# A change to a kernel

A Trainium2 kernel in raw Bass. Each change is traced through the code before it is run; then its result is given, and at the end why.

## The inputs

From the reference program:

~~~python
kernel_name = 'mk_seq_postln_d1_jaxref_r4_8657d5'
~~~

The reference program's inputs, by name, type and shape:

~~~text
L0_attn_x: float32 [1, 4096, 512]
L0_attn_w_qkv: float32 [512, 1536]
L0_attn_w_out: float32 [512, 512]
L0_attn_decay_param: float32 [16]
L0_ffn_gate_w: float32 [64, 512]
L0_ffn_gate_up_proj: float32 [64, 512, 384]
L0_ffn_down_proj: float32 [64, 192, 512]
L0_ffn_shared_gate_w: float32 [384, 512]
L0_ffn_shared_up_w: float32 [384, 512]
L0_ffn_shared_down_w: float32 [512, 384]
~~~

## The kernel

This version passes the check below. Parts that the changes do not touch are left out, as marked.

~~~python
from contextlib import ExitStack
import numpy as np
import concourse.bass as bass
from concourse import mybir
F32 = mybir.dt.float32
F32R = mybir.dt.float32r
BF16 = mybir.dt.bfloat16
U32 = mybir.dt.uint32
ALU = mybir.AluOpType
ACT = mybir.ActivationFunctionType
AX = mybir.AxisListType
P = 128
HEADS = 16
TOP_K = 6
CAP = 128
HALF = 32
# ... lines 17 to 20 left out
class Map:
    def __init__(self, nc, start, end):
        self.nc, self.at, self.end = nc, start, end
    def place(self, name, shape, dt=F32):
        size = int(np.prod(shape[1:])) * (2 if dt == BF16 else 4)
        offset = self.at
        self.at += (size + 31) // 32 * 32
        assert self.at <= self.end, (name, self.at, self.end)
# ... lines 29 to 39 stand in the diff
    NT = T // P
    KC = D // P
    SC = SI // P
# ... lines 43 to 55 stand in the diff
    x1_dram = nc.dram_tensor("x1_rows", (T, D + E), F32, kind="Internal").ap()
    x1t_dram = nc.dram_tensor("x1_turned", (NB, P, KC, BT), F32, kind="Internal").ap()
# ... lines 58 to 64 stand in the diff
    minus_half = both.place("minus_half", [P, 1])
    table_sb = both.place("table_sb", [P, E], U32)
    stats = both.place("stats", [P, 6])
    mv = [both.place(f"mv{i}", [P, 2]) for i in range(4)]
    rstd = [both.place(f"rstd{i}", [P, 1]) for i in range(4)]
    shift = [both.place(f"shift{i}", [P, 1]) for i in range(4)]
# ... lines 71 to 79 stand in the diff
    x_stage = [att.place(f"x_stage{i}", [P, BT]) for i in range(2)]
    x_hi = [att.place(f"x_hi{i}", [P, KC, BT], F32R) for i in range(2)]
    x_lo = [att.place(f"x_lo{i}", [P, KC, BT], F32R) for i in range(2)]
# ... lines 83 to 91 left out
    wout_hi = att.place("wout_hi", [P, KC, D], F32R)
    wout_lo = att.place("wout_lo", [P, KC, D], F32R)
    gate_sb = att.place("gate_sb", [P, KC, E])
    before = att.place("before", [P, P], BF16)
# ... lines 96 to 100 left out
    decay = att.place("decay", [P, KC])
    xres = [att.place(f"xres{i}", [P, D]) for i in range(2)]
    state = att.place("state", [P, KC, 2])
    num_at = att.at
    num = [att.place(f"num{i}", [P, BT]) for i in range(KC + 2)]
    att_hi = att.place("att_hi", [P, KC, BT], F32R)
    att_lo = att.place("att_lo", [P, KC, BT], F32R)
# ... lines 108 to 128 left out
    x1_sb = [att.place(f"x1_{i}", [P, D]) for i in range(NJ)]
# ... lines 130 to 154 left out
    hid_lo = over_lo.place("hid_lo", [P, SC, BT], F32R)
# ... lines 156 to 158 left out
    hid_hi = over_hi.place("hid_hi", [P, SC, BT], F32R)
# ... lines 160 to 164 left out
    sd_hi = Map(nc, x_at + half, x_at + 2 * half).place("sd_hi", [P, SC, D], F32R)
    sd_lo = Map(nc, x_at + 3 * half, x_at + 4 * half).place("sd_lo", [P, SC, D], F32R)
    shared_stage = Map(nc, both.at - 2 * 4 * (KC * GU + DN), both.at)
    sg_stage = shared_stage.place("sg_stage", [P, KC, SI])
# ... lines 169 to 178 stand in the diff
    xg = [late.place(f"xg{i}", [P, D + E]) for i in range(NXG - 2)]
    xgt_hi = [late.place(f"xgt_hi{i}", [P, KS, P], F32R) for i in range(2)]
    xgt_lo = [late.place(f"xgt_lo{i}", [P, KS, P], F32R) for i in range(2)]
    eo = [Map(nc, x_at + 2 * half - 4 * D, x_at + 2 * half).place("eo0", [P, D]),
# ... lines 183 to 186 left out
    hid_et = [late.place(f"hid_et{i}", [P, P]) for i in range(2)]
    het_hi = [late.place(f"het_hi{i}", [P, P], F32R) for i in range(2)]
    het_lo = [late.place(f"het_lo{i}", [P, P], F32R) for i in range(2)]
    assert late.at <= kept_from
    late.end = end
# ... lines 192 to 197 stand in the diff
    fin_map = Map(nc, projected_end, projected_end + 8 * 4 * BT)
    fin_sb += [fin_map.place(f"fin{i}", [P, NJ, D]) for i in range(2, 4)]
# ... lines 200 to 205 stand in the diff
    PARTS = (1, 2, 0)
    stage_items = [("qkv", 0, 0), ("x", 2, 0), ("x", 3, 0)]
    stage_items += [("qkv", c, n) for c in range(KC) for n in range(3) if c + n]
# ... lines 209 to 211 left out
    x_staged = {c: m + 1 for m, (kind, c, n) in enumerate(stage_items) if kind == "x"}
# ... lines 213 to 233 left out
    WARM = 26
    LAST = NT - NJ
# ... lines 236 to 242 stand in the diff
    first_units, total = done, EARLY * UNITS + HEAD
    for e in range(NE):
        n = 0
        while done < total and (done - first_units) * NE < (e + 1) * (total - first_units):
# ... lines 247 to 251 left out
    UNITS_LEFT = TAIL * UNITS
    EARLY_AFTER = {**{i: 1 for i in range(8, 14)}, **{i: 1 for i in range(16, 22)}, **{i: 1 for i in range(24, 28)}}
    assert sum(EARLY_AFTER.values()) == len(early)
    fin_order = []
# ... lines 256 to 261 left out
    NFIN = len(fin_order)
    block_order = sorted(range(NB), key=lambda b: fin_no[b, 0])
    fin_place = {b: m for m, b in enumerate(block_order)}
# ... lines 265 to 272 left out
    rows_take = {}
    with ExitStack() as ctx:
        def sem(name):
            return ctx.enter_context(nc.semaphore(name))
        def sems(name, n):
            return [sem(f"{name}{i}") for i in range(n)]
        banks = [ctx.enter_context(nc.psum_tensor(f"bank{i}", [P, 512], F32)) for i in range(8)]
# ... lines 280 to 286 stand in the diff
        x1_out, acc_out, x1t_out, score_out = sems("x1_out", NJ), sems("acc_out", NJ), sems("x1t_out", 2), sems("score_out", 2)
        scattered = sem("scattered")
        position_done, expert_is_done, hot_built, hot_mm, table_done = (
# ... lines 290 to 296 stand in the diff
        norm_done = sem("norm_done")
        EPS_ADDED, ROOTED, SHIFTED = 1, 2, 3
        fin_mean_done, fin_var_done, fin_rstd_done, fin_shift_done = (
            sem("fin_mean_done"), sem("fin_var_done"), sem("fin_rstd_done"), sem("fin_shift_done"))
        stage_hi, x_hi_done, exp_decay, phi_parts = sem("stage_hi"), sem("x_hi_done"), sem("exp_decay"), sem("phi_parts")
        state_done, rden_hi_done, att_hi_done, applied = sem("state_done"), sem("rden_hi_done"), sem("att_hi_done"), sem("applied")
        x1t_done, e_route_done, score_done = sem("x1t_done"), sem("e_route_done"), sem("score_done")
        logits_done, neg_max_done = sem("logits_done"), sem("neg_max_done")
        shared_hi_done, x1t_hi_done, tanh_done, hid_hi_done, rows_copied = (
            sem("shared_hi_done"), sem("x1t_hi_done"), sem("tanh_done"), sem("hid_hi_done"), sem("rows_copied"))
        fin_squared, fin_applied = sem("fin_squared"), sem("fin_applied")
# ... lines 308 to 314 stand in the diff
            sem("phi_q_done"), sem("qk_done"), sem("den_clipped"), sem("rden_done"), sem("rden_part_done"), sem("rden_lo_done"))
        HEAD_NO, LOW_MASK, HEAD_SEND = 1, 2, 3
        lanes_done = sem("lanes_done")
        div_done, att_lo_done, x1_added, stats_done, mv_done = (
            sem("div_done"), sem("att_lo_done"), sem("x1_added"), sem("stats_done"), sem("mv_done"))
        top_done, six_done, any_done, r_sum_done = sem("top_done"), sem("six_done"), sem("any_done"), sem("r_sum_done")
# ... lines 321 to 323 left out
        x1t_lo_done, silu_done, hid_s_done, hid_lo_done, fin_joined, fin_added = (
# ... lines 325 to 327 left out
        k_mm, v_mm, q_mm, heads_mm, send_mm, out_mm = (
            sem("k_mm"), sem("v_mm"), sem("q_mm"), sem("heads_mm"), sem("send_mm"), sem("out_mm"))
        turn_mm, score_mm, before_mm, rest_mm = sem("turn_mm"), sem("score_mm"), sem("before_mm"), sem("rest_mm")
        g_mm, u_mm, down_mm = sem("g_mm"), sem("u_mm"), sem("down_mm")
        xgt_mm, gu_mm, ht_mm, eo_mm = sem("xgt_mm"), sem("gu_mm"), sem("ht_mm"), sem("eo_mm")
        C_IDENT, C_BEFORE, C_SUM, C_LANES, C_HALF, C_TOKEN, C_TABLE, C_ZEROS, C_PADS, C_HOT = 2, 10, 13, 19, 20, 21, 22, 23, 24, 26
        freed = []
# ... lines 335 to 348 left out
        def _(sp):
            def stage_load(m):
                kind, c, n = stage_items[m]
                buf = x1_sb[m % NJ]
# ... lines 353 to 360 stand in the diff
                    sp.dma_start(buf[:, :], w_out[c * P:(c + 1) * P, :]).then_inc(stage_in[m % NJ], 16)
# ... lines 362 to 364 left out
                        stage_load(m + NJ)
# ... lines 366 to 372 stand in the diff
                sp.dma_start(x_stage[n % 2][:, :], src).then_inc(x_in[n % 2], 16)
            def load_xres(b, j):
                i = b * NJ + j
# ... lines 376 to 389 stand in the diff
            def set_sums(b):
# ... lines 391 to 463 left out
            load_xres(NB - 1, 1)
# ... lines 465 to 483 stand in the diff
            store_x1(LAST - 1)
            load_xres(NB - 1, 2)
            store_turned(LAST - 1)
# ... lines 487 to 494 stand in the diff
                store_score(i)
                if i == NT - 2:
                    sp.wait_ge(scattered, 16 * TOP_K * HOT)
# ... lines 498 to 500 left out
                sp.wait_ge(x1t_out[lane], 16 * NT // 2)
# ... lines 502 to 512 stand in the diff
                    sp.wait_ge(fin_out[m % NFA], 16 * NJ // 2 * (m // NFA))
                src = acc_dram[0][b * BT:(b + 1) * BT, :].rearrange("(j p) d -> p j d", p=P)
                sp.dma_start(fin_sb[m % NFA][:, :, :], src).then_inc(fin_in[m % NFA], 16)
            def load_odd(m):
                b = block_order[m]
                if m >= NFB:
                    sp.wait_ge(fin_added, last_fin(m - NFB) + 1)
                src = acc_dram[1][b * BT:(b + 1) * BT, :].rearrange("(j p) d -> p j d", p=P)
# ... lines 521 to 545 left out
        def _(act):
# ... lines 547 to 768 left out
            def split_rows(e):
                act.wait_ge(xgt_mm, e + 1)
                if e >= 2:
# ... lines 772 to 792 stand in the diff
            act.wait_ge(rest_mm, NT)
            act.wait_ge(out_mm, NT)
            act.wait_ge(hot_mm, NT - HOT)
            act.wait_ge(scattered, 16 * TOP_K * HOT)
# ... lines 797 to 810 left out
            for e in range(NE):
                act.wait_ge(gu_mm, e + 1)
                if e:
                    act.wait_ge(hid_e_done, e)
# ... lines 815 to 824 stand in the diff
                act.copy(hid_et[e % 2][:, :], ht_ps[:, 0:P])
# ... lines 826 to 832 stand in the diff
            def fin_rows(n):
                b, j = fin_order[n]
                return fin_sb[fin_place[b] % NFA][:, j, :]
            def square_tile(n):
                i = n % FRING
                act.wait_ge(fin_mean_done, n + 1)
                if n >= 2:
                    act.wait_ge(fin_squared, n - 1)
                act.activation(squares[n % 2][:, :], fin_rows(n), ACT.Square, bias=fin_mean[:, i:i + 1],
                               accum_out=fin_square[:, i:i + 1]).then_inc(fin_squared, 1)
            def apply_tile(n):
                i = n % FRING
                act.wait_ge(fin_shift_done, n + 1)
                act.activation(fin_rows(n), fin_rows(n), ACT.Identity, bias=fin_shift[:, i:i + 1],
                               scale=fin_rstd[:, i:i + 1]).then_inc(fin_applied, 1)
# ... lines 848 to 865 stand in the diff
                kind, c, n = stage_items[m]
                buf = x1_sb[m % NJ]
                dve.wait_ge(stage_hi, m + 1)
                if kind == "qkv":
                    hi = wqkv_hi[:, 3 * c + n, :, :]
                    dve.tensor_tensor(wqkv_lo[:, 3 * c + n, :, :], buf[:, :].rearrange("p (k n) -> p k n", k=KC),
                                      hi.bitcast(F32), ALU.subtract).then_inc(stage_lo, 1)
# ... lines 873 to 886 left out
            def norm(n, buf):
                i = n % len(mv)
                if n:
                    dve.wait_ge(mv_done, n)
                dve.bn_stats(stats[:, :], buf).then_inc(stats_done, 1)
                dve.wait_ge(stats_done, n + 1)
                if n >= len(mv):
                    dve.wait_ge(applied, n - len(mv) + 1)
                dve.bn_aggr(mv[i][:, :], stats[:, :]).then_inc(mv_done, 1)
# ... lines 896 to 915 left out
            def add_x1(i):
                slot = x1_slot(i)
                dve.wait_ge(out_mm, i + 1)
                dve.wait_ge(xres_in[i % 2], 16 * (i // 2 + 1))
                if i >= NJ:
                    dve.wait_ge(turn_mm, i - NJ + 1)
                    dve.wait_ge(x1_out[slot], 16 * (i // NJ))
# ... lines 923 to 929 stand in the diff
                dve.wait_ge(heads_mm, b + 1)
# ... lines 931 to 1014 left out
            def place(i):
                dve.wait_ge(before_mm, i + 1)
                dve.wait_ge(any_done, i + 1)
                if i:
                    dve.wait_ge(nearest_done, i)
                if i > HOT:
                    dve.wait_ge(expert_is_done, i - HOT)
                dve.tensor_tensor(before_end[:, :], any_choice[i % 2][:, :], count_ps[:, 0:E], ALU.mult).then_inc(placed_done, 1)
                dve.wait_ge(placed_done, i + 1)
                if i:
                    dve.wait_ge(slot_done, min(i, HOT))
                if i > HOT:
                    dve.wait_ge(position_done, 2 * (i - HOT - 1) + SCALED)
                dve.max(nearest[:, :], before_end[:, :]).then_inc(nearest_done, 1)
                dve.wait_ge(nearest_done, i + 1)
                if i >= HOT:
                    place_hot(i)
                    return
                dve.tensor_scalar(slot_of[:, i, :], nearest[:, 0:TOP_K], -1.0, float(BIG), ALU.mult, ALU.add).then_inc(slot_done, 1)
# ... lines 1034 to 1068 left out
            def finish_early(n):
# ... lines 1070 to 1077 left out
                dve.wait_ge(fin_in[m % NFA], 16 * (m // NFA + 1))
# ... lines 1079 to 1081 left out
                dve.scalar_tensor_tensor(out=z, in0=odd_sb[m % NFB][:, j, :], scalar=1.0, in1=z, op0=ALU.mult, op1=ALU.add,
# ... lines 1083 to 1095 stand in the diff
                unit_at[0] += 1
                if part < 2 * SC:
                    c = part // 2
                    n = SC * b + c
                    ps = proj_ps[(unit_take(b) + part) % 3]
                    if part % 2 == 0 and b == 0:
                        dve.wait_ge(tanh_done, n + 1)
                        if n:
                            dve.wait_ge(hid_s_done, n)
                        dve.scalar_tensor_tensor(out=silu_s[:, :], in0=tanh_s[:, :], scalar=1.0, in1=ps[:, :],
                                                 op0=ALU.add, op1=ALU.mult).then_inc(silu_done, 1)
                    elif part % 2:
                        dve.wait_ge(u_mm, n + 1)
                        dve.wait_ge(silu_done, n + 1)
                        if n:
                            dve.wait_ge(hid_hi_done, n)
                            dve.wait_ge(hid_lo_done, n)
                        dve.scalar_tensor_tensor(out=hid_s[:, :], in0=silu_s[:, :], scalar=1.0 if b else 0.5, in1=ps[:, :],
                                                 op0=ALU.mult, op1=ALU.mult).then_inc(hid_s_done, 1)
                        dve.wait_ge(hid_hi_done, n + 1)
                        if b:
                            dve.wait_ge(down_mm, NJ * b)
                        dve.tensor_tensor(hid_lo[:, c, :], hid_s[:, :], hid_hi[:, c, :].bitcast(F32), ALU.subtract).then_inc(hid_lo_done, 1)
                elif part == 2 * SC and b < EARLY:
                    split_x1t(b + 1)
# ... lines 1121 to 1125 left out
            def step(it, c):
# ... lines 1127 to 1151 left out
                dve.wait_ge(phi_k_done, s + 1)
                if s:
# ... lines 1154 to 1160 stand in the diff
                dve.wait_ge(v_mm, s + 1)
                dve.wait_ge(phi_k_done, s + 1)
                if s:
                    dve.wait_ge(run_kv_done, s)
                dve.tensor_tensor(kv[:, :], phi_k[:, :], proj_ps[1][:, :], ALU.mult).then_inc(kv_done, 1)
# ... lines 1166 to 1200 left out
                if tile is not None:
                    top(tile)
# ... lines 1203 to 1216 stand in the diff
                    if (it, c) == (NB - 1, 2):
                        split_x1t(0)
# ... lines 1219 to 1258 left out
            def split_rows(e):
                dve.wait_ge(xgt_hi_done, e + 1)
                if e >= 2:
                    dve.wait_ge(gu_mm, e - 1)
                dve.tensor_tensor(xgt_lo[e % 2][:, :, :], xg_ps[:, 0:KS * P].rearrange("p (k s) -> p k s", k=KS),
# ... lines 1264 to 1274 stand in the diff
                dve.wait_ge(het_hi_done, e + 1)
                if e >= 2:
                    dve.wait_ge(eo_mm, e - 1)
                dve.tensor_tensor(het_lo[e % 2][:, :], ht_ps[:, P:2 * P], het_hi[e % 2][:, :].bitcast(F32),
                                  ALU.subtract).then_inc(het_lo_done, 1)
# ... lines 1280 to 1317 left out
            added = 0
            for i in range(HEAD, UNITS_LEFT):
                unit()
                if i % UNITS >= 2 * SC:
                    finish_pair(added)
                    added += 2
                if i % UNITS == 2 * SC and EARLY + i // UNITS + 1 < NB:
                    split_x1t(EARLY + i // UNITS + 1)
# ... lines 1326 to 1335 stand in the diff
            per_chunk = P // HW
# ... lines 1337 to 1381 left out
            def norm(n):
                i = n % len(mv)
                pool.wait_ge(mv_done, n + 1)
                if n >= len(mv):
                    pool.wait_ge(applied, n - len(mv) + 1)
                pool.tensor_scalar(rstd[i][:, :], mv[i][:, 1:2], EPS_NORM, None, ALU.add).then_inc(norm_done, 1)
                pool.wait_ge(norm_done, 3 * n + EPS_ADDED)
                pool.tensor_tensor(rstd[i][:, :], rstd[i][:, :], minus_half[:, :], ALU.pow).then_inc(norm_done, 1)
                pool.wait_ge(norm_done, 3 * n + ROOTED)
                pool.tensor_scalar(shift[i][:, :], mv[i][:, 0:1], rstd[i][:, 0:1], -1.0, ALU.mult, ALU.mult).then_inc(norm_done, 1)
            def mix(it, c, at):
# ... lines 1393 to 1403 stand in the diff
            def step(it, c):
                before_tile = tile_of(it, c - 1)
                mix(it, c, 0)
# ... lines 1407 to 1414 left out
                    step(it, c)
# ... lines 1416 to 1427 stand in the diff
                pool.indirect_dma_start(
                    xg[e % NXG][:, :], None, x1_dram, bass.IndirectOffsetOnAxis(table_sb[:, e:e + 1], 0),
                    bounds_check=T - 1, oob_is_err=False).then_inc(xg_in[e % NXG], 16)
# ... lines 1431 to 1458 left out
            def mean_of(n):
                i = n % FRING
                pool.wait_ge(fin_added, n + 1)
                pool.tensor_scalar(fin_mean[:, i:i + 1], fin_sum[:, i:i + 1], -1.0 / D, None, ALU.mult).then_inc(fin_mean_done, 1)
            def rstd_of(n):
                i = n % FRING
                at = slice(i, i + 1)
                pool.wait_ge(fin_squared, n + 1)
                pool.tensor_scalar(fin_rstd[:, at], fin_square[:, at], 1.0 / D, EPS_NORM, ALU.mult, ALU.add).then_inc(fin_var_done, 1)
                pool.wait_ge(fin_var_done, n + 1)
# ... lines 1469 to 1480 stand in the diff
                pool.tensor_scalar(rstd[i][:, :], mv[i][:, 1:2], EPS_NORM, None, ALU.add).then_inc(norm_done, 1)
# ... lines 1482 to 1484 left out
        def _(pe):
            def chain(out_ap, products, first=True, final=True):
                for i, (a, b) in enumerate(products):
                    mm = pe.matmul(out_ap, a, b, start=first and i == 0, stop=final and i == len(products) - 1)
                return mm
            def project(s, it, c, n, done):
                take = 3 * s + n
                i = 3 * c + n
                pe.wait_ge(stage_lo, qkv_staged[c, n])
                if take >= 3:
# ... lines 1495 to 1501 stand in the diff
                                                             x_lo[it % 2][:, k, :]), first=k == 0, final=k == KC - 1)
                mm.then_inc(done, 1)
            def spread(b, part):
# ... lines 1505 to 1510 left out
                if part == 1 and b:
                    pe.wait_ge(x1_added, NJ * b)
                if part >= 2:
                    pe.wait_ge(div_done, n - 1)
                pe.matmul(send_ps[part % 2][:, :], head_send[:, part, :], rden_parts[:, :], start=True, stop=True).then_inc(send_mm, 1)
            def out_rows(i):
                b, j = divmod(i, NJ)
# ... lines 1518 to 1528 stand in the diff
                pe.wait_ge(consts, C_SUM)
# ... lines 1530 to 1534 left out
                for k in range(KC):
                    heads = head_cols[:, k, :, :].rearrange("p r h -> p (r h)")
                    for j in range(NJ):
                        mm = pe.matmul(small_ps[j * HALF:(j + 1) * HALF, 0:P], heads, qk[(b * KC + k) % len(qk)][:, j * P:(j + 1) * P],
# ... lines 1539 to 1554 left out
            def table_add(i):
# ... lines 1556 to 1562 stand in the diff
                        first = n == 0 and k == 0 and part is parts[0]
                        mm = pe.matmul(hot_ps[:, 0:E], slot_is[n % 2][:, k, :], part[:, k, :], start=first, stop=True,
                                       skip_group_check=not first)
                mm.then_inc(hot_mm, 1)
            def turn_x1(i):
                pe.wait_ge(applied, i + 1)
# ... lines 1569 to 1593 left out
            def unit():
                b, part = divmod(unit_at[0], UNITS)
                unit_at[0] += 1
                if part < 2 * SC:
                    c = part // 2
                    take = unit_take(b) + part
                    cols = slice(c * P, (c + 1) * P)
                    w_hi, w_lo = (su_hi, su_lo) if part % 2 else (sg_hi, sg_lo)
                    pe.wait_ge(shared_split, 2)
                    pe.wait_ge(x1t_lo_done, KC * (b + 1))
                    pe.wait_ge(*freed[take - 3])
                    products = []
                    for k in range(KC):
                        products += three(w_hi[:, k, cols], w_lo[:, k, cols], x1t_hi[:, k, :], x1t_lo[:, k, :])
                    chain(proj_ps[take % 3][:, :], products).then_inc(u_mm if part % 2 else g_mm, 1)
# ... lines 1609 to 1614 stand in the diff
                        tok = slice(j * P, (j + 1) * P)
                        chunks = [SC - 1] if late_chunk else range(SC - 1)
                        if not late_chunk:
                            pe.wait_ge(*freed[take - 3])
                        pe.wait_ge(hid_lo_done, SC * b + (SC if late_chunk else SC - 1))
                        products = []
                        for c in chunks:
                            products += three(hid_hi[:, c, tok], hid_lo[:, c, tok], sd_hi[:, c, :], sd_lo[:, c, :])
                        mm = chain(proj_ps[take % 3][:, :], products, first=not late_chunk, final=late_chunk)
                        if late_chunk:
                            mm.then_inc(down_mm, 1)
# ... lines 1626 to 1686 left out
            def turn_rows(e):
# ... lines 1688 to 1690 left out
                for k in range(KC):
                    mm = pe.transpose(xg_ps[:, k * P:(k + 1) * P], xg[e % NXG][:, k * P:(k + 1) * P], ident[:, :])
                mm.then_inc(xgt_mm, 1)
            def down(e):
                pe.wait_ge(het_lo_done, e + 1)
                pe.wait_ge(wdn_lo_done, e + 1)
                if e:
# ... lines 1698 to 1704 stand in the diff
            for _ in range(BEFORE_EXPERTS[1]):
                unit()
            pe.wait_ge(x1t_done, NT)
            pe.wait_ge(table_done, TABLE_JOINED)
# ... lines 1709 to 1713 left out
            for e in range(NE):
                pe.wait_ge(xgt_lo_done, e + 1)
                if e >= 2:
                    pe.wait_ge(hid_e_done, e - 1)
# ... lines 1718 to 1729 stand in the diff
                if e:
                    pe.wait_ge(het_lo_done, e)
                for h in range(2):
                    mm = pe.transpose(ht_ps[:, h * P:(h + 1) * P], hid_e[e % 2][:, h * P:(h + 1) * P], ident[:, :])
                mm.then_inc(ht_mm, 1)
# ... lines 1735 to 1737 left out
def kernel(**inputs):
# ... lines 1739 to 1742 left out
    B, T, D = x.shape
    rows = x.reshape(B * T, D)
    gu, down = a["L0_ffn_gate_up_proj"], a["L0_ffn_down_proj"]
    experts, half = gu.shape[0], D // 2
# ... lines 1747 to 1757 stand in the diff
    nc = bacc.Bacc("TRN2", target_bir_lowering=False, num_devices=1)
    aps = {name: nc.dram_tensor(name, v.shape, mybir.dt.from_np(v.dtype), kind="ExternalInput").ap()
           for name, v in arrays.items()}
    out = nc.dram_tensor("out", (B * T, D), F32, kind="ExternalOutput").ap()
    build(nc, out=out, **aps)
    r = run_bass_kernel_spmd(nc, [arrays], core_ids=[0])
    return r.results[0]["out"].reshape(B, T, D)
~~~

## The check

Each version is built for the chip and then run in the instruction-level simulator with its race detector on. The run must end, and the outputs must be finite and agree with the reference within bounds. A version can fail by a data race, a semaphore race, a deadlock, NaN or inf, wrong values, a read of memory that it has not written, or a refusal by the build. The simulator fills memory that was never written with NaN and refuses most reads of bytes that still belong to an earlier tile.

## Change 1, to the kernel above

~~~diff
--- before.py
+++ after.py
@@ -29,11 +29,11 @@
         return self.nc.alloc_sbuf_tensor_at(name, shape, dt, offset=offset)
 def three(a_hi, a_lo, b_hi, b_lo):
     return [(a_hi, b_hi), (a_hi, b_lo), (a_lo, b_hi)]
-def build(nc, x, x_t, w_qkv, w_out, decay_param, gate_t, w_gu, w_down, sg_t, su_t, sd_t, out):
+def build(nc, x, x_t, w_qkv, w_out, decay_param, gate_t, w_expert, sg_t, su_t, sd_t, out):
     T, D = x.shape
-    E, _, _, GU = w_gu.shape
+    E, SI = w_expert.shape[0], sg_t.shape[1]
+    GU = (w_expert.shape[2] - D - D // 2) // (D // P)
     I = GU // 2
-    SI = sg_t.shape[1]
     BT = 512
     NB = T // BT
     NJ = BT // P
@@ -43,13 +43,14 @@
     IB = I - P
     DH = D // 2
     DN = D + DH
+    WE = KC * GU + DN
     KS = KC - 0
     SLOTS = E * CAP
     HW = D // HEADS
     TAIL = 4
     EARLY = NB - TAIL
     SET = 1
-    NG, ND, NXG, AHEAD = 4, 4, 6, 4
+    NW, NXG, AHEAD = 5, 6, 4
     STEPS = NB * KC
     UNITS = 2 * SC + NJ // 2
     assert SC < NJ and KC == NJ and SI == GU and NB % 2 == 0 and 2 * IB == P
@@ -58,7 +59,6 @@
     acc_dram = [nc.dram_tensor(f"acc_rows{i}", (T, D), F32, kind="Internal").ap() for i in range(2)]
     table_dram = nc.dram_tensor("slot_table", (SLOTS, 1), U32, kind="Internal").ap()
     table_v = table_dram.rearrange("(s e) w -> s (e w)", e=E)
-    wq_v = w_qkv.rearrange("(k p) n -> p k n", p=P)
     start, end = (nc.sbuf_base + 31) // 32 * 32, nc.sbuf_usable_end
     both = Map(nc, start, end)
     ident = both.place("ident", [P, P])
@@ -71,9 +71,8 @@
     FRING = 8
     fin_sum, fin_mean, fin_square, fin_rstd, fin_shift = [both.place(f"fin_{s}", [P, FRING])
                                                           for s in ("sum", "mean", "square", "rstd", "shift")]
-    wgu_at = [both.at + 4 * i * KC * GU for i in range(2)]
-    wgu_buf = [both.place(f"wgu{i}", [P, KC, GU]) for i in range(2)]
-    wdn_buf = [both.place(f"wdn{i}", [P, DN]) for i in range(2)]
+    we_at = [both.at + 4 * i * WE for i in range(2)]
+    we_buf = [both.place(f"we{i}", [P, WE]) for i in range(2)]
     att = Map(nc, both.at, end)
     wqkv_hi = att.place("wqkv_hi", [P, 3 * KC, KC, P], F32R)
     wqkv_lo = att.place("wqkv_lo", [P, 3 * KC, KC, P], F32R)
@@ -169,10 +168,8 @@
     su_stage = shared_stage.place("su_stage", [P, KC, SI])
     sd_stage = shared_stage.place("sd_stage", [P, SC, D])
     late = Map(nc, projected_end, kept_from)
-    wgu_at += [late.at + 4 * i * KC * GU for i in range(NG - 2)]
-    wgu_buf += [late.place(f"wgu{i}", [P, KC, GU]) for i in range(2, NG)]
-    wgu_lo = [Map(nc, at, at + 4 * KC * GU).place(f"wgu_lo{i}", [P, KS, GU], F32R) for i, at in enumerate(wgu_at)]
-    wdn_buf += [late.place(f"wdn{i}", [P, DN]) for i in range(2, ND)]
+    we_at += [late.at + 4 * i * WE for i in range(2)]
+    we_buf += [late.place(f"we{i}", [P, WE]) for i in range(2, 4)]
     assert late.at >= projected_end + 8 * 4 * BT
     shared_rows = [late.place(f"shared_rows{b}", [P, NJ, D]) for b in range(EARLY - SET)]
     late_rows_at = late.at
@@ -192,6 +189,13 @@
     wgu_hi = [late.place(f"wgu_hi{i}", [P, KS, GU], F32R) for i in range(2)]
     wdn_mix = [late.place(f"wdn_mix{i}", [P, D], F32R) for i in range(2)]
     xg += [late.place(f"xg{i}", [P, D + E]) for i in range(NXG - 2, NXG)]
+    eo.append(late.place("eo3", [P, D]))
+    we_at += [late.at + 4 * i * WE for i in range(NW - 4)]
+    we_buf += [late.place(f"we{i}", [P, WE]) for i in range(4, NW)]
+    parts_of = [Map(nc, at, at + 4 * WE) for at in we_at]
+    wgu_buf = [part.place(f"wgu{i}", [P, KC, GU]) for i, part in enumerate(parts_of)]
+    wdn_buf = [part.place(f"wdn{i}", [P, DN]) for i, part in enumerate(parts_of)]
+    wgu_lo = [Map(nc, at, at + 4 * KC * GU).place(f"wgu_lo{i}", [P, KS, GU], F32R) for i, at in enumerate(we_at)]
     fin_map = Map(nc, both.at - 2 * 4 * (KC * GU + DN), both.at)
     fin_sb = [fin_map.place(f"fin{i}", [P, NJ, D]) for i in range(2)]
     NFA, NFB = 6, 5
@@ -200,6 +204,7 @@
     fin_map = Map(nc, late_rows_at, end)
     fin_sb += [fin_map.place(f"fin{i}", [P, NJ, D]) for i in range(4, NFA)]
     odd_sb = [fin_map.place(f"odd{i}", [P, NJ, D]) for i in range(NFB)]
+    stats_last = fin_map.place("stats_last", [P, 2, 6])
     squares = [Map(nc, x_at + 2 * half - 4 * D, x_at + 2 * half).place("squares0", [P, D]),
                Map(nc, x_at + 4 * half - 4 * D, x_at + 4 * half).place("squares1", [P, D])]
     NE, NEO = E, len(eo)
@@ -236,7 +241,7 @@
     HOT = LAST - 1
     AMONG_LAST = 8
     done = AMONG_LAST
-    BEFORE_EXPERTS = (1, 3, 1)
+    BEFORE_EXPERTS = (1, 4, 1)
     HEAD = 2
     done += sum(BEFORE_EXPERTS)
     fills_of = []
@@ -280,7 +285,9 @@
         proj_ps, turn_ps, rows_ps, small_ps, count_ps = banks[0:3], banks[3], banks[4], banks[5], banks[7]
         send_ps = [banks[6], banks[4]]
         xg_ps, gu_ps, ht_ps, eo_ps = banks[3], banks[4:6], banks[6], banks[7]
-        hot_ps = banks[6]
+        hot_ps, last_ps = banks[6], banks[6]
+        def rows_bank(i):
+            return banks[6] if i >= LAST and i % 2 else rows_ps
         decay_in, gate_in, table_moved, shared_in = sem("decay_in"), sem("gate_in"), sem("table_moved"), sem("shared_in")
         TABLE_CLEARED, TABLE_IN = 16, 32
         stage_in, x_in, xres_in = sems("stage_in", NJ), sems("x_in", 2), sems("xres_in", 2)
@@ -290,7 +297,7 @@
             sem("position_done"), sem("expert_is_done"), sem("hot_built"), sem("hot_mm"), sem("table_done"))
         SCALED, ROUNDED = 1, 2
         TABLE_READ, TABLE_TURNED, TABLE_JOINED = 1, 2, 3
-        gu_in, dn_in, xg_in, rows_added = sems("gu_in", NG), sems("dn_in", ND), sems("xg_in", NXG), sems("rows_added", 2)
+        we_in, xg_in, rows_added = sems("we_in", NW), sems("xg_in", NXG), sems("rows_added", 2)
         zeroed, shared_out, x1t_in = sem("zeroed"), sems("shared_out", SET), sem("x1t_in")
         fin_in, odd_in, fin_out = sems("fin_in", NFA), sems("odd_in", NFB), sems("fin_out", NFA)
         consts = sem("consts")
@@ -308,7 +315,8 @@
         xgt_hi_done, wgu_hi_done, silu_e_done, het_hi_done, eo_done = (
             sem("xgt_hi_done"), sem("wgu_hi_done"), sem("silu_e_done"), sem("het_hi_done"), sem("eo_done"))
         wdn_hi_done, wdn_lo_done = sem("wdn_hi_done"), sem("wdn_lo_done")
-        stage_lo, x_lo_first, decay_done = sem("stage_lo"), sem("x_lo_first"), sem("decay_done")
+        stage_lo, opened = sem("stage_lo"), sem("opened")
+        FIRST_LOW, DECAY_ADDED, DECAY_READY = 2, 3, 6
         x_lo_done, num_done = sem("x_lo_done"), sem("num_done")
         phi_k_done, run_k_done, kv_done, run_kv_done = sem("phi_k_done"), sem("run_k_done"), sem("kv_done"), sem("run_kv_done")
         phi_q_done, qk_done, den_clipped, rden_done, rden_part_done, rden_lo_done = (
@@ -353,8 +361,7 @@
                 if m >= NJ:
                     sp.wait_ge(stage_lo, m - NJ + 1)
                 if kind == "qkv":
-                    src = wq_v[:, :, PARTS[n] * D + c * P:PARTS[n] * D + (c + 1) * P]
-                    sp.dma_start(buf[:, :].rearrange("p (k n) -> p k n", k=KC), src).then_inc(stage_in[m % NJ], 16)
+                    sp.dma_start(buf[:, :], w_qkv[PARTS[n] * KC + c]).then_inc(stage_in[m % NJ], 16)
                 elif kind == "x":
                     sp.dma_start(buf[:, :], x_t[c * P:(c + 1) * P, 0:BT]).then_inc(stage_in[m % NJ], 16)
                 else:
@@ -366,7 +373,7 @@
             def load_x(b, k):
                 n = x_load_no(b, k)
                 if n in (2, 3):
-                    sp.wait_ge(x_lo_first, n - 1)
+                    sp.wait_ge(opened, n - 1)
                 elif n > 3:
                     sp.wait_ge(x_lo_done, n - 3)
                 src = x_t[k * P:(k + 1) * P, b * BT:(b + 1) * BT]
@@ -376,14 +383,10 @@
                 if i >= 2:
                     sp.wait_ge(x1_added, i - 1)
                 sp.dma_start(xres[i % 2][:, :], x[i * P:(i + 1) * P, :]).then_inc(xres_in[i % 2], 16)
-            def load_gate_up(e):
-                if e >= NG:
-                    sp.wait_ge(gu_mm, e - NG + 1)
-                sp.dma_start(wgu_buf[e % NG][:, :, :], w_gu[e]).then_inc(gu_in[e % NG], 16)
-            def load_down(e):
-                if e >= ND:
-                    sp.wait_ge(eo_mm, e - ND + 1)
-                sp.dma_start(wdn_buf[e % ND][:, :], w_down[e]).then_inc(dn_in[e % ND], 16)
+            def load_expert(e):
+                if e >= NW:
+                    sp.wait_ge(eo_mm, e - NW + 1)
+                sp.dma_start(we_buf[e % NW][:, :], w_expert[e]).then_inc(we_in[e % NW], 16)
             def clear_sums(b):
                 dst = acc_dram[1][b * BT:(b + 1) * BT, :].rearrange("(p r) (n w) -> p (r n) w", p=P, w=P)
                 sp.dma_start(dst, zeros[:, :].unsqueeze(1).to_broadcast([P, BT * D // P // P, P])).then_inc(zeroed, 16)
@@ -465,19 +468,15 @@
             sp.wait_ge(num_done, STEPS)
             sp.wait_ge(qk_done, STEPS)
             sp.wait_ge(state_done, STEPS)
-            for e in range(2, NG):
-                load_gate_up(e)
-            load_down(2)
-            sp.wait_ge(heads_mm, NB)
-            for e in range(3, ND):
-                load_down(e)
+            load_expert(2)
             store_turned(LAST - 3)
             store_x1(LAST - 3)
             store_score(LAST - 4)
             store_x1(LAST - 2)
+            sp.wait_ge(heads_mm, NB)
+            load_expert(3)
             sp.wait_ge(shared_split, 2)
-            for e in range(2):
-                load_gate_up(e)
+            load_expert(0)
             store_turned(LAST - 2)
             store_score(LAST - 3)
             store_score(LAST - 2)
@@ -487,8 +486,7 @@
             load_xres(NB - 1, 3)
             store_score(LAST - 1)
             sp.wait_ge(shared_split, 2 + SC)
-            for e in range(2):
-                load_down(e)
+            load_expert(1)
             for i in range(LAST, NT):
                 store_x1(i)
                 store_turned(i)
@@ -502,11 +500,9 @@
             for lane in range(NJ):
                 sp.wait_ge(x1_out[lane], 16 * NT // NJ)
                 sp.wait_ge(acc_out[lane], 16 * NT // NJ)
-            for e in range(NE):
-                if e + NG < NE:
-                    load_gate_up(e + NG)
-                if e and e - 1 + ND < NE:
-                    load_down(e - 1 + ND)
+            sp.wait_ge(table_done, TABLE_JOINED)
+            for e in range(4, NE):
+                load_expert(e)
             def load_first(m):
                 b = block_order[m]
                 if m >= NFA:
@@ -772,21 +768,21 @@
                     act.wait_ge(gu_mm, e - 1)
                 act.copy(xgt_hi[e % 2][:, :, :], xg_ps[:, :].rearrange("p (k s) -> p k s", k=KC)).then_inc(xgt_hi_done, 1)
             def split_expert(e):
-                act.wait_ge(gu_in[e % NG], 16 * (e // NG + 1))
+                act.wait_ge(we_in[e % NW], 16 * (e // NW + 1))
                 if e >= 2:
                     act.wait_ge(gu_mm, e - 1)
-                act.copy(wgu_hi[e % 2][:, :, :], wgu_buf[e % NG][:, 0:KS, :]).then_inc(wgu_hi_done, 1)
+                act.copy(wgu_hi[e % 2][:, :, :], wgu_buf[e % NW][:, 0:KS, :]).then_inc(wgu_hi_done, 1)
             def split_down_of(e):
-                act.wait_ge(dn_in[e % ND], 16 * (e // ND + 1))
+                act.wait_ge(we_in[e % NW], 16 * (e // NW + 1))
                 if e >= 2:
                     act.wait_ge(eo_mm, e - 1)
-                w, mix = wdn_buf[e % ND], wdn_mix[e % 2]
+                w, mix = wdn_buf[e % NW], wdn_mix[e % 2]
                 act.copy(mix[0:IB, 0:DH], w[0:IB, D:DN])
                 act.copy(mix[IB:P, DH:D], w[IB:P, D:DN]).then_inc(wdn_hi_done, 1)
             def scale_rows(e):
                 act.wait_ge(eo_mm, e + 1)
                 if e >= NEO:
-                    act.wait_ge(rows_added[e % 2], 16 * ((e - NEO) // 2 + 1))
+                    act.wait_ge(rows_added[(e - NEO) % 2], 16 * ((e - NEO) // 2 + 1))
                 act.activation(eo[eo_slot[e]][:, :], eo_ps[:, :], ACT.Copy, scale=xg[e % NXG][:, D + e:D + e + 1]).then_inc(eo_done, 1)
             for _ in range(BEFORE_EXPERTS[0]):
                 unit()
@@ -815,10 +811,12 @@
                 act.activation(silu_e[:, :], gu_ps[e % 2][:, 0:I], ACT.Silu).then_inc(silu_e_done, 1)
                 if e + 2 < NE:
                     split_expert(e + 2)
+                if e:
+                    scale_rows(e - 1)
+                if e + 1 < NE and fills_of[e]:
+                    split_down_of(e + 1)
                 for _ in range(fills_of[e]):
                     unit()
-                if e:
-                    scale_rows(e - 1)
                 act.wait_ge(ht_mm, e + 1)
                 if e >= 2:
                     act.wait_ge(eo_mm, e - 1)
@@ -826,7 +824,7 @@
                 act.copy(het_hi[e % 2][:, :], ht_ps[:, P:2 * P]).then_inc(het_hi_done, 1)
                 if e + 2 < NE:
                     split_rows(e + 2)
-                if e + 1 < NE:
+                if e + 1 < NE and not fills_of[e]:
                     split_down_of(e + 1)
             scale_rows(NE - 1)
             added = [0]
@@ -848,18 +846,31 @@
             def finish_tile():
                 n = added[0]
                 added[0] += 1
-                if 1 <= n <= NFIN - 2:
+                if n >= 1:
                     square_tile(n - 1)
                 if n >= 3:
                     apply_tile(n - 3)
-            for i in range(HEAD, UNITS_LEFT):
+            drained = NFIN - NJ
+            for i in range(HEAD, UNITS_LEFT - 4):
                 unit()
                 if i % UNITS >= 2 * SC:
                     finish_tile()
                     finish_tile()
                 for _ in range(EARLY_AFTER.get(i, 0)):
                     finish_tile()
-            finish_tile()
+            assert added[0] == drained
+            unit()
+            square_tile(drained - 1)
+            apply_tile(drained - 3)
+            unit()
+            apply_tile(drained - 2)
+            apply_tile(drained - 1)
+            unit()
+            square_tile(drained)
+            square_tile(drained + 1)
+            unit()
+            apply_tile(drained)
+            apply_tile(drained + 1)
         @block.vector
         def _(dve):
             def stage_split(m):
@@ -923,7 +934,7 @@
                     dve.wait_ge(acc_out[slot], 16 * (i // NJ))
                 else:
                     dve.wait_ge(stage_lo, NSTAGE)
-                dve.tensor_tensor(x1_sb[slot][:, :], rows_ps[:, :], xres[i % 2][:, :], ALU.add).then_inc(x1_added, 1)
+                dve.tensor_tensor(x1_sb[slot][:, :], rows_bank(i)[:, :], xres[i % 2][:, :], ALU.add).then_inc(x1_added, 1)
                 dve.wait_ge(x1_added, i + 1)
                 norm(i, x1_sb[slot][:, :])
             def sums(b):
@@ -1083,13 +1094,13 @@
                                          accum_out=fin_sum[:, i:i + 1]).then_inc(fin_added, 1)
             def finish_pair(n):
                 joined = [join_sums(n), join_sums(n + 1)]
-                for t in range(2):
+                for t in range(1 if n + 2 == NFIN else 2):
                     b, j = fin_order[n + t]
                     dve.wait_ge(down_mm, NJ * b + j + 1)
                     add_shared(n + t, proj_ps[rows_take[b, j] % 3][:, :], joined[t])
                     if n + 2 == NFIN:
                         dve.wait_ge(fin_added, n + t + 1)
-                        norm(NT + t, fin_sb[fin_place[b] % NFA][:, j, :])
+                        norm(NT, fin_sb[fin_place[b] % NFA][:, j, :])
             unit_at = [0]
             def unit():
                 b, part = divmod(unit_at[0], UNITS)
@@ -1154,7 +1165,7 @@
                     dve.wait_ge(qk_done, s)
                     dve.wait_ge(state_done, s)
                 else:
-                    dve.wait_ge(decay_done, 4)
+                    dve.wait_ge(opened, DECAY_READY)
                 dve.tensor_tensor_scan(out=run_k[:, :], data0=dec, data1=phi_k[:, :], initial=state[:, c, 0:1],
                                        op0=ALU.mult, op1=ALU.add).then_inc(run_k_done, 1)
                 split_att()
@@ -1203,14 +1214,14 @@
                 mix(it, c, 2)
             for k in range(2):
                 dve.wait_ge(x_hi_done, k + 1)
-                dve.tensor_tensor(x_lo[0][:, k, :], x_stage[k][:, :], x_hi[0][:, k, :].bitcast(F32), ALU.subtract).then_inc(x_lo_first, 1)
+                dve.tensor_tensor(x_lo[0][:, k, :], x_stage[k][:, :], x_hi[0][:, k, :].bitcast(F32), ALU.subtract).then_inc(opened, 1)
             for m in range(FIRST_SPLITS):
                 stage_split(m)
             dve.wait_ge(exp_decay, 1)
-            dve.tensor_scalar(decay[:, :], decay[:, :], 1.0, None, ALU.add).then_inc(decay_done, 1)
-            dve.wait_ge(decay_done, 1)
-            dve.reciprocal(decay[:, :], decay[:, :]).then_inc(decay_done, 1)
-            dve.memset(state[:, :, :], 0.0).then_inc(decay_done, 2)
+            dve.tensor_scalar(decay[:, :], decay[:, :], 1.0, None, ALU.add).then_inc(opened, 1)
+            dve.wait_ge(opened, DECAY_ADDED)
+            dve.reciprocal(decay[:, :], decay[:, :]).then_inc(opened, 1)
+            dve.memset(state[:, :, :], 0.0).then_inc(opened, 2)
             for it in range(NB):
                 for c in range(KC):
                     step(it, c)
@@ -1264,11 +1275,11 @@
                                   xgt_hi[e % 2][:, :, :].bitcast(F32), ALU.subtract).then_inc(xgt_lo_done, 1)
             def split_expert(e):
                 dve.wait_ge(wgu_hi_done, e + 1)
-                dve.tensor_tensor(wgu_lo[e % NG][:, :, :], wgu_buf[e % NG][:, 0:KS, :], wgu_hi[e % 2][:, :, :].bitcast(F32),
+                dve.tensor_tensor(wgu_lo[e % NW][:, :, :], wgu_buf[e % NW][:, 0:KS, :], wgu_hi[e % 2][:, :, :].bitcast(F32),
                                   ALU.subtract).then_inc(wgu_lo_done, 1)
             def split_down_of(e):
                 dve.wait_ge(wdn_hi_done, e + 1)
-                w, mix = wdn_buf[e % ND], wdn_mix[e % 2]
+                w, mix = wdn_buf[e % NW], wdn_mix[e % 2]
                 dve.tensor_tensor(mix[IB:P, 0:DH], w[0:IB, D:DN], mix[0:IB, 0:DH].bitcast(F32), ALU.subtract)
                 dve.tensor_tensor(mix[0:IB, DH:D], w[IB:P, D:DN], mix[IB:P, DH:D].bitcast(F32), ALU.subtract).then_inc(wdn_lo_done, 1)
             def turned_low(e):
@@ -1326,10 +1337,23 @@
                 for _ in range(EARLY_AFTER.get(i, 0)):
                     finish_early(added)
                     added += 1
+            b, j = fin_order[-1]
+            z = fin_sb[fin_place[b] % NFA][:, j, :]
+            parts = (proj_ps[rows_take[b, j] % 3], last_ps)
+            dve.wait_ge(fin_joined, joins[0])
+            for h, cols in enumerate((slice(0, D // 2), slice(D // 2, D))):
+                dve.wait_ge(down_mm, NJ * NB + h)
+                dve.tensor_tensor(z[:, cols], parts[h][:, cols], z[:, cols], ALU.add).then_inc(fin_added, 1)
+                dve.wait_ge(fin_added, NFIN + h)
+                dve.bn_stats(stats_last[:, h, :], z[:, cols]).then_inc(stats_done, 1)
+            dve.wait_ge(applied, NT)
+            dve.wait_ge(stats_done, NT + 3)
+            dve.bn_aggr(mv[(NT + 1) % len(mv)][:, :], stats_last[:, :, :]).then_inc(mv_done, 1)
             for t, j in enumerate((NJ - 2, NJ - 1)):
                 i = (NT + t) % len(mv)
                 z = fin_sb[(NB - 1) % NFA][:, j, :]
                 dve.wait_ge(norm_done, 3 * NT + 2 * t + ROOTED)
+                dve.wait_ge(mv_done, NT + t + 1)
                 dve.tensor_scalar(z, z, mv[i][:, 0:1], rstd[i][:, 0:1], ALU.subtract, ALU.mult).then_inc(last_applied, 1)
         @block.gpsimd
         def _(pool):
@@ -1393,11 +1417,11 @@
                 tile = out_at(it, c, at)
                 if tile:
                     norm(tile[0] * NJ + tile[1])
-            def scatter(i):
+            def scatter(i, ranks=range(TOP_K)):
                 pool.wait_ge(slot_done, i + 1)
                 if i == 0:
                     pool.wait_ge(table_moved, TABLE_CLEARED)
-                for k in range(TOP_K):
+                for k in ranks:
                     pool.indirect_dma_start(
                         table_dram, bass.IndirectOffsetOnAxis(slot_of[:, i, k:k + 1], 0), tokens[:, i:i + 1], None,
                         bounds_check=SLOTS - 1, oob_is_err=False).then_inc(scattered, 16)
@@ -1416,12 +1440,15 @@
             scatter(LAST - 5)
             norm(LAST - 1)
             scatter(LAST - 4)
-            scatter(LAST - 3)
+            scatter(LAST - 3, range(3))
             norm(LAST)
+            scatter(LAST - 3, range(3, TOP_K))
             norm(LAST + 1)
-            scatter(LAST - 2)
+            scatter(LAST - 2, range(2))
             norm(LAST + 2)
+            scatter(LAST - 2, range(2, 4))
             norm(LAST + 3)
+            scatter(LAST - 2, range(4, TOP_K))
             def gather(e):
                 if e >= NXG:
                     pool.wait_ge(eo_done, e - NXG + 1)
@@ -1469,12 +1496,17 @@
                 pool.tensor_tensor(fin_rstd[:, at], fin_rstd[:, at], minus_half[:, :], ALU.pow).then_inc(fin_rstd_done, 1)
                 pool.wait_ge(fin_rstd_done, n + 1)
                 pool.tensor_tensor(fin_shift[:, at], fin_mean[:, at], fin_rstd[:, at], ALU.mult).then_inc(fin_shift_done, 1)
-            for n in range(NFIN - 2):
+            drained = NFIN - NJ
+            for n in range(drained):
                 mean_of(n)
                 if n >= 2:
                     rstd_of(n - 2)
-            rstd_of(NFIN - 4)
-            rstd_of(NFIN - 3)
+            rstd_of(drained - 2)
+            rstd_of(drained - 1)
+            mean_of(drained)
+            mean_of(drained + 1)
+            rstd_of(drained)
+            rstd_of(drained + 1)
             for n in (NT, NT + 1):
                 i = n % len(mv)
                 pool.wait_ge(mv_done, n + 1)
@@ -1495,7 +1527,7 @@
                     pe.wait_ge(*freed[take - 3])
                 for k in range(KC):
                     if it == 0:
-                        pe.wait_ge(*((x_lo_first, k + 1) if k < 2 else (stage_lo, x_staged[k])))
+                        pe.wait_ge(*((opened, k + 1) if k < 2 else (stage_lo, x_staged[k])))
                     else:
                         pe.wait_ge(x_lo_done, (it - 1) * KC + k + 1)
                     mm = chain(proj_ps[take % 3][:, :], three(wqkv_hi[:, i, k, :], wqkv_lo[:, i, k, :], x_hi[it % 2][:, k, :],
@@ -1518,11 +1550,11 @@
                 tok = slice(j * P, (j + 1) * P)
                 pe.wait_ge(stage_lo, NSTAGE)
                 if i:
-                    pe.wait_ge(x1_added, i)
+                    pe.wait_ge(x1_added, i - 1 if i > LAST else i)
                 pe.wait_ge(div_done, KC * (b + 1))
                 for k in range(KC):
                     pe.wait_ge(att_lo_done, KC * b + k + 1)
-                    mm = chain(rows_ps[:, :], three(att_hi[:, k, tok], att_lo[:, k, tok], wout_hi[:, k, :], wout_lo[:, k, :]),
+                    mm = chain(rows_bank(i)[:, :], three(att_hi[:, k, tok], att_lo[:, k, tok], wout_hi[:, k, :], wout_lo[:, k, :]),
                                first=k == 0, final=k == KC - 1)
                 mm.then_inc(out_mm, 1)
             def sums(b, gated):
@@ -1556,7 +1588,7 @@
                 n = i - HOT
                 pe.wait_ge(hot_built, n + 1)
                 if n == 0:
-                    pe.wait_ge(div_done, KC * NB)
+                    pe.wait_ge(x1_added, NT)
                 parts = [left_low[n % 2]] + ([left_high[n % 2]] if i + 1 < NT else [])
                 for k in range(TOP_K):
                     for part in parts:
@@ -1609,6 +1641,19 @@
                     return
                 pair = (2 * (part - 2 * SC), 2 * (part - 2 * SC) + 1)
                 pe.wait_ge(shared_split, 2 + SC)
+                if (b, pair[1]) == (NB - 1, NJ - 1):
+                    pe.wait_ge(hid_lo_done, SC * NB)
+                    for j in pair:
+                        take = rows_take[b, j]
+                        tok = slice(j * P, (j + 1) * P)
+                        pe.wait_ge(*freed[take - 3])
+                        for cols in ([slice(0, D)] if j < NJ - 1 else [slice(0, D // 2), slice(D // 2, D)]):
+                            products = []
+                            for c in range(SC):
+                                products += three(hid_hi[:, c, tok], hid_lo[:, c, tok], sd_hi[:, c, cols], sd_lo[:, c, cols])
+                            ps = last_ps if cols.start else proj_ps[take % 3]
+                            chain(ps[:, cols], products).then_inc(down_mm, 1)
+                    return
                 for late_chunk in (False, True):
                     for j in pair:
                         take = rows_take[b, j]
@@ -1698,7 +1743,7 @@
                     pe.wait_ge(eo_done, e)
                 products = [(part[e % 2][:, :], wdn_mix[e % 2][:, :]) for part in (het_hi, het_lo)]
                 chain(eo_ps[:, :], products, final=False)
-                chain(eo_ps[:, :], [(hid_et[e % 2][:, :], wdn_buf[e % ND][:, 0:D])], first=False).then_inc(eo_mm, 1)
+                chain(eo_ps[:, :], [(hid_et[e % 2][:, :], wdn_buf[e % NW][:, 0:D])], first=False).then_inc(eo_mm, 1)
             for _ in range(BEFORE_EXPERTS[0]):
                 unit()
             table_add(NT - 1)
@@ -1718,12 +1763,12 @@
                 pe.wait_ge(wgu_lo_done, e + 1)
                 products = []
                 for k in range(KS):
-                    products += three(xgt_hi[e % 2][:, k, :], xgt_lo[e % 2][:, k, :], wgu_hi[e % 2][:, k, :], wgu_lo[e % NG][:, k, :])
+                    products += three(xgt_hi[e % 2][:, k, :], xgt_lo[e % 2][:, k, :], wgu_hi[e % 2][:, k, :], wgu_lo[e % NW][:, k, :])
                 chain(gu_ps[e % 2][:, 0:GU], products).then_inc(gu_mm, 1)
+                if e:
+                    down(e - 1)
                 for _ in range(fills_of[e]):
                     unit()
-                if e:
-                    down(e - 1)
                 if e + 2 < NE:
                     turn_rows(e + 2)
                 pe.wait_ge(hid_e_done, e + 1)
@@ -1747,11 +1792,12 @@
     gu = gu.reshape(experts, D // P, P, -1).transpose(0, 2, 1, 3)
     rest = down[:, P:].reshape(experts, -1, 2, half).transpose(0, 2, 1, 3).reshape(experts, P, half)
     down = np.concatenate([down[:, :P], rest], axis=2)
+    qkv = a["L0_attn_w_qkv"].reshape(D // P, P, -1, P).transpose(2, 1, 0, 3).reshape(-1, P, D)
     decay = np.repeat(a["L0_attn_decay_param"], D // HEADS).reshape(D // P, P).T
     arrays = {
-        "x": rows, "x_t": rows.T, "w_qkv": a["L0_attn_w_qkv"], "w_out": a["L0_attn_w_out"],
+        "x": rows, "x_t": rows.T, "w_qkv": qkv, "w_out": a["L0_attn_w_out"],
         "decay_param": decay, "gate_t": a["L0_ffn_gate_w"].T,
-        "w_gu": gu, "w_down": down,
+        "w_expert": np.concatenate([gu.reshape(experts, P, -1), down], axis=2),
         "sg_t": a["L0_ffn_shared_gate_w"].T, "su_t": a["L0_ffn_shared_up_w"].T, "sd_t": a["L0_ffn_shared_down_w"].T,
     }
     arrays = {name: np.ascontiguousarray(v) for name, v in arrays.items()}
~~~

### Trace

1. The diff, hunk by hunk.
- Signature and host: `w_gu` and `w_down` merge into `w_expert`; `w_qkv` is reordered on the host into `[3*KC, P, D]` blocks.
- `NW = 5` slots `we_buf` replace `NG`, `ND`; `wgu_buf`, `wdn_buf`, `wgu_lo` alias them; `eo3` and `stats_last` are new.
- `BEFORE_EXPERTS` becomes `(1, 4, 1)`.
- Bank 6 gains `last_ps` and `rows_bank(i)` for odd `i >= LAST`.
- `we_in` replaces `gu_in` and `dn_in`; `opened` merges `x_lo_first` and `decay_done`.
- SP: `load_expert`, in a new order.
- ACT: `rows_added[(e - NEO) % 2]`, a reordered expert loop, a new tail.
- DVE: `add_x1` reads `rows_bank`; the last tile is added in halves.
- Pool: scatters split; `mean_of` and `rstd_of` reordered.
- PE: `out_rows` and `table_add` waits; last pair split; `down(e - 1)` before the fills.

2. Shapes. Banks hold 512 columns and `rows_ps[:, :]` is added to `[P, D]`, so D = 512, KC = NJ = 4. `2 * IB == P` gives I = 192, GU = 384, SC = 3, UNITS = 8, DN = 768, WE = 2304. The formula gives (2304 - 768) // 4 = 384, as needed. Host block `g` holds `W[k*P+p, g*P+n]` at `[p, k*P+n]`, and `g = PARTS[n] * KC + c` selects the old columns.

3. Space. Two `we` slots in `both` are 18432 bytes, equal to the old 2*6144 + 2*3072, so `shared_stage` and `fin0`, `fin1` keep their addresses; `we2`, `we3` likewise. Growth at the end is 2048 + 9216 bytes, and 64 for `stats_last`. Many `place` lines are left out, so no total can be formed.

4. `opened`. The two `x_lo` subtracts give 1 and 2, the add 3, the reciprocal 4, the memset 6. `wait_ge(opened, DECAY_ADDED)` is 3 and `DECAY_READY` is 6, the total. SP waits for 1 and 2, PE for 1 and 2. Can different increments meet these? All come from DVE in one order, which the Trainium skill, page "PSUM — Partial Sum Buffer", gives as a strict FIFO queue. The add follows the `stage_split` calls. No second source exists.

5. Staging under `we0`, `we1`. `sg_stage` spans bytes 0 to 6144, `su_stage` 6144 to 12288, `sd_stage` 12288 to 18432. `we0` covers 0 to 9216, which is `sg` and half of `su`: `sp.wait_ge(shared_split, 2)` precedes `load_expert(0)`. `we1` covers 9216 to 18432, behind `wait_ge(shared_split, 2 + SC)`. Both readers are finished.

6. `we2`, `we3`, `we4`. `we2` ends at 9216, below the old `wgu3` end at 12288, behind the same three waits. `we3` follows `heads_mm >= NB`, the wait that guarded the top 3072 bytes. `load_expert(4)` follows the lane waits and `table_done >= TABLE_JOINED`. Reuse for e = 5: `eo_mm >= 1`. `down(0)` waited `wdn_lo_done` (DVE, after ACT's `wdn_hi_done`), and matmuls complete in order, so `gu(0)`, the reader of `wgu_lo[0]`, is also done. One DMA is in flight per `we_in`.

7. Deadlock in the expert loop? In trip e ACT runs `split_expert(e + 2)`, needing load e+2, needing `eo_mm >= e - 2`, which is `down(e - 3)`, issued on PE in trip e-2. `scale_rows(e - 1)` needs `down(e - 1)`, now directly after `gu(e)`; that needs `het_hi(e - 1)` and `split_down_of(e - 1)`, both from earlier ACT trips. `split_down_of(e + 1)` waits `eo_mm >= e`, the same `down(e - 1)`. Its two sites are exclusive on `fills_of[e]`. DVE's loop order is left out.

8. `scale_rows`. With NEO slots, e = NEO waits `rows_added[0] >= 16`, the scatter of expert 0; e = NEO + 1 waits `rows_added[1] >= 16`; e = NEO + 2 waits `rows_added[0] >= 32`. The index names expert e - NEO for either parity of NEO. The `eo_slot` lines are left out.

9. Bank 6 in `out_rows`. LAST+1 and LAST+3 use bank 6, LAST and LAST+2 bank 4. For i = LAST+1, `div_done >= KC * (b + 1)` = KC*NB retires the readers of `send_ps[0]`. For i = LAST+2, `x1_added >= LAST+1` means `add_x1(LAST)` has read bank 4. For LAST+3, `x1_added >= LAST+2` frees bank 6. `table_add` with n = 0 waits `x1_added >= NT`; `add_x1` does not wait on `hot_mm`. The PE call order is left out.

10. Tail counts. UNITS_LEFT = 32; i from 2 to 27 has six values with `i % 8 >= 6`, 12 tiles, plus 16 from `EARLY_AFTER`: 28. The whole DVE loop gives 32 = NFIN, so `drained` = 28 and the assert holds; NT = 32, NB = 8. ACT has squared 0 to 26 and applied 0 to 24; the tail squares 27, 28, 29 and applies 25 to 29. Pool runs `rstd_of` 0 to 25 in the loop, then 26, 27, then means and roots of 28, 29. `apply_tile(27)` needs `rstd_of(27)`, needing `square_tile(27)`, issued earlier. `mean_of(28)` needs `fin_added >= 29`, from `finish_pair(28)` at i = 30, after ACT's unit 29. The order has no cycle.

11. Last pair on PE. `down_mm` goes 30 → 31 (j = 2), 32 (low half), 33 (high half). DVE waits 31 in `finish_pair(30)`, then `NJ * NB + h` = 32, 33. The low half lands in `proj_ps[take % 3]` and the high half in bank 6, so DVE's first read never shares a bank with the running chain. Is bank 6 free of `ht_ps` readers? `down(NE - 1)` waited `het_lo_done >= NE`, after `het_hi_done`, and precedes the tail units on PE.

12. Last tile on DVE. `finish_pair(30)` joins both tiles, adds tile 30 (`fin_added` 31) and runs `norm(NT)`: `stats_done` 33, `mv_done` 33. The halves give `fin_added` 32, 33, matching `NFIN + h`, and `stats_done` 34, 35 = `NT + 3`. `bn_aggr` writes `mv[1]`, last read by `norm(29)`, behind `applied >= NT`; `mv_done` becomes 34, which Pool's `n + 1` and the new `NT + t + 1` both await. Each add has one PSUM input. `stats_last` is fully written before `bn_aggr`. The Trainium skill does not say how `bn_aggr` treats two records; both halves have 256 columns.

13. Scatters. Ranks 0–2 and 3–5, then 0–1, 2–3, 4–5 keep six per tile, so `16 * TOP_K * HOT` is unchanged.

14. The printed lines show no fault. The riskiest new access is the reload of a merged slot, closed by `sp.wait_ge(eo_mm, e - NW + 1)`; next is bank 6, closed by `pe.wait_ge(x1_added, NT)`. The space total and DVE's loop order stay unseen. The version is expected to pass.

Verdict before the run: it passes the check (chance of passing: 66 in 100).

### Result

The version read memory that it had not written, or went out of bounds.

~~~text
RuntimeError: Attempt to read data for sbuf tensor wgu0_207 (id: 164) accessed memory that's potentially conflicting with
  - we0_70 (line 29, 
~~~

## Trying a fix

The message, cut after "line 29, ", says that a read through `wgu0_207` (id 164) met bytes held by `we0_70`. Both names come from separate allocations over one address: `we_buf` places `we0`, and `parts_of` places `wgu0` at `we_at[0]`. `load_expert(0)` writes only through `we_buf`, whereas `split_expert(0)` on ACT reads `wgu_buf`. Trace step 1 names this alias without testing whose bytes they are; waiting for `we_in` orders the accesses but does not transfer the bytes. The new `wgu_buf` line sets the fault off, and the new `wdn_buf` line repeats it for every slot. A repair must read through the tensor that the DMA writes. Views of `we_buf` do this at both places and keep the single load. `wgu_lo` is written through its own tensor before PE reads it.

~~~diff
--- before.py
+++ after.py
@@ -193,7 +193,6 @@
     we_at += [late.at + 4 * i * WE for i in range(NW - 4)]
     we_buf += [late.place(f"we{i}", [P, WE]) for i in range(4, NW)]
-    parts_of = [Map(nc, at, at + 4 * WE) for at in we_at]
-    wgu_buf = [part.place(f"wgu{i}", [P, KC, GU]) for i, part in enumerate(parts_of)]
-    wdn_buf = [part.place(f"wdn{i}", [P, DN]) for i, part in enumerate(parts_of)]
+    wgu_buf = [buf[:, 0:KC * GU].rearrange("p (k n) -> p k n", k=KC) for buf in we_buf]
+    wdn_buf = [buf[:, KC * GU:WE] for buf in we_buf]
     wgu_lo = [Map(nc, at, at + 4 * KC * GU).place(f"wgu_lo{i}", [P, KS, GU], F32R) for i, at in enumerate(we_at)]
     fin_map = Map(nc, both.at - 2 * 4 * (KC * GU + DN), both.at)
~~~

The gate, up and down reads now name the same tensor as the load, at unchanged byte offsets, so the reported conflict goes for all five slots. No space or count changes. The main risk is that `wgu_lo` takes over the first 6144 bytes of a slot before the down weights behind them are read; byte-wise ownership permits that, ownership of whole tensors would not. The two-record `bn_aggr` and the last pair's use of bank 6 have yet to run. Chance of passing: 72 in 100.

The patched version passed the check.

The run confirms that one tensor name for load and reads is accepted, and that `wgu_lo` may cover part of a slot whose rest is read later. Addresses, waits and instruction order stay as they were, so the patch quiets the check on a program that does the same as before; the patched version was not run on a chip. It gives up no part of the change, and the printed lines show no further place to mend. The other hunks passed only together.

## Why change 1 failed

The deciding rule comes from the check: bytes are readable under the tensor that last wrote them. Before the change the DMA targeted `wgu_buf` itself, which protected these reads. By the code only the checker objects: the addresses coincide, and ACT's read follows `act.wait_ge(we_in[e % NW], 16 * (e // NW + 1))`, the load's full count. A chip was not run.

The trace in hindsight. No step after step 1 asked who writes the slot's bytes under each name. Steps 5 and 6 checked byte ranges and waits for the loads; step 6 went on to "Reuse for e = 5: `eo_mm >= 1`" and never paired the DMA's destination with the operand of `split_expert`. The assumption was that an ordered read at the right address is accepted under any name.

The printed code showed otherwise: `place` returns a fresh tensor, the printed load goes to `we_buf`, and the printed uses of `wgu_buf` and `wdn_buf` are all as sources. Step 14's "The printed lines show no fault" is therefore false, and it named the reload as the riskiest access without listing the first read.

The counts in steps 10 to 12 hold (`drained` = 28, `down_mm` 31 to 33, `stats_done` 35), and the patched version ran through that tail and passed.

To carry over. When a change merges buffers into one load and places further tensors at the same SBUF address, list for each tensor name the instruction that writes it before its first read. A name that is only read should be a view of the written tensor (a slice, also rearranged): the simulator refuses most reads under another name.
